# A change to a kernel

A Trainium2 kernel in raw Bass. Each change is traced through the code before it is run; then its result is given, and at the end why.

## The inputs

The reference program's inputs, by name, type and shape:

~~~text
x: float32 [625, 1024]
src: int32 [10625]
dst: int32 [10625]
edge_type_8: int32 [10625]
edge_weight: float32 [10625]
L0_gnn_W: float32 [1024, 1024]
L0_mix_Wq: float32 [1024, 1024]
L0_mix_Wk: float32 [1024, 1024]
L0_mix_Wv: float32 [1024, 1024]
L0_mix_proj: float32 [1024, 256]
L0_ffn_router_w: float32 [1024, 16]
L0_ffn_router_b: float32 [16]
L0_ffn_w_gate: float32 [16, 1024, 1408]
L0_ffn_w_up: float32 [16, 1024, 1408]
L0_ffn_w_down: float32 [16, 1408, 1024]
L0_ffn_sw_gate: float32 [1024, 1408]
L0_ffn_sw_up: float32 [1024, 1408]
L0_ffn_sw_down: float32 [1408, 1024]
L1_gnn_weight: float32 [8, 1024, 1024]
L1_gnn_root: float32 [1024, 1024]
L1_gnn_bias: float32 [1024]
L1_gnn_w_gate: float32 [2048, 1024]
L1_gnn_b_gate: float32 [1024]
L1_mix_Wqkv: float32 [1024, 3072]
L1_mix_bqkv: float32 [3072]
L1_mix_Wout: float32 [1024, 1024]
L1_mix_bout: float32 [1024]
L1_mix_omega: float32 [64, 256]
L1_ffn_w_router: float32 [1024, 8]
L1_ffn_w1: float32 [8, 1024, 64]
L1_ffn_w3: float32 [8, 1024, 64]
L1_ffn_w2: float32 [8, 64, 1024]
L1_ffn_ws1: float32 [1024, 64]
L1_ffn_ws3: float32 [1024, 64]
L1_ffn_ws2: float32 [64, 1024]
~~~

## The kernel

This version passes the check below. Parts that the changes do not touch are left out, as marked.

~~~python
import concourse.bass as bass
from concourse import mybir
ALU = mybir.AluOpType
ACT = mybir.ActivationFunctionType
F32 = mybir.dt.float32
F32R = mybir.dt.float32r
BF16 = mybir.dt.bfloat16
# ... lines 8 to 13 stand in the diff
KD = D // 128
EC = 85
NCH, NBK = 123, 40
NG, GC = 32, 3
NW = NG * GC
E0, C0, F0 = 16, 98, 1408
FB = F0 // 128
NF1 = 5
EPS = 1e-5
SLAB = 212800
UPS = ((0, 512), (512, 1024), (1024, F0))
class Sig:
    def __init__(self, nc, name, step=1):
        self.name, self.sem, self.step, self.n, self.at = name, nc.alloc_semaphore(name), step, 0, {}
    def up(self, *keys):
        self.n += self.step
        for k in keys:
            self.at[k] = self.n
        return self.sem, self.step
class Quiet:
    def matmul(self, *a, **k):
        return self
    transpose = activation = tensor_copy = tensor_tensor = tensor_scalar = scalar_tensor_tensor = matmul
    tensor_tensor_scan = tensor_reduce = reciprocal = memset = bn_stats = bn_aggr = max = max_index = matmul
    dma_start = indirect_dma_start = reg_load = nop = wait_ge = then_inc = matmul
    def snap(self, *a, **k):
# ... lines 40 to 43 left out
    def wait_ge(self, sig, *key):
        v = sig.n if not key else sig.at.get(key[0], 0) if self.counting else sig.at[key[0]]
        if v > self.had.get(sig.name, 0):
            self.e.wait_ge(sig.sem, v)
            self.had[sig.name] = v
class Banks:
# ... lines 50 to 56 left out
    def count(self):
        n = [0] * 8
        for key, got in self.group.items():
            for i, b in enumerate(got):
# ... lines 61 to 64 left out
    def take(self, key, n=1, wide=1):
        got, at = [], self.next
# ... lines 67 to 74 left out
        assert len(got) == n, key
        self.next = at
        self.need[key] = [[self.last[b + j] for j in range(wide) if self.last[b + j]] for b in got]
        for i, b in enumerate(got):
# ... lines 79 to 82 left out
    def before(self, key, i=None):
# ... lines 84 to 91 left out
    def one(self, b, rows=128, a=0, n=512):
        return self.ps[0:rows, b, a:a + n]
    def two(self, b, rows=slice(0, 128)):
        return self.ps[rows, b:b + 2, 0:H]
    def halves(self, b, rows=128):
        return [self.one(b, rows, 0, H), self.one(b + 1, rows, 0, H)]
def shares(k):
    return [(0, 112), (112, TP)] if k == TP else [(0, k)]
# ... lines 100 to 102 left out
class Weights:
# ... lines 104 to 107 left out
        self.all.append(Chunk(key, src, n, region, **how))
    def place(self, raws, rings):
        for r in range(3):
            mine = [c for c in self.all if c.region == r]
            was, held, slot = {}, {}, 0
            for i, c in enumerate(mine):
                c.raw = raws[r][i % len(raws[r])]
                c.raw_over, was[c.raw] = was.get(c.raw), c
                c.at = self.m[c.raw][:, 0:c.n]
                if c.keep:
                    c.hi, c.lo, c.over, c.slot = *c.keep, None, None
                    continue
                c.slot = rings[r][slot % len(rings[r])]
                slot += 1
                c.over, held[c.slot] = held.get(c.slot), c
                c.hi, c.lo = self.m[c.slot + "_h"][:, 0:c.n], self.m[c.slot + "_l"][:, 0:c.n]
        self.rings = rings
    def due(self, key, done):
        i = self.of[key]
        r = self.all[i].region
        end = min(i + len(self.rings[r]), len(self.all))
        while self.all[end - 1].region != r:
            end -= 1
        return self.all[done:end]
class Memory:
    def __init__(self, nc, size):
# ... lines 134 to 140 stand in the diff
def mm3(e, outs, L, Rs, start, stop):
    k = len(outs)
    for part, (l, rp) in enumerate(((L[0], 0), (L[0], 1), (L[1], 0))):
        for i in range(k):
            ins = mm(e, outs[i], l, Rs[i][rp], start and part == 0, stop and part == 2)
    return ins
def tt(e, out, x, y, op):
    return e.tensor_tensor(out, x, y, op)
def ts(e, out, x, s1, s2, op0, op1=None):
    return e.tensor_scalar(out, x, s1, s2, op0) if op1 is None else e.tensor_scalar(out, x, s1, s2, op0, op1)
def stt(e, out, x, s, y, op0, op1):
    return e.scalar_tensor_tensor(out=out, in0=x, scalar=s, in1=y, op0=op0, op1=op1)
def lo_of(e, lo, src, hi):
    return e.tensor_tensor(lo, src, hi.bitcast(F32), ALU.subtract)
def rows(ap, k):
    return ap.rearrange("p (t d) -> p t d", t=k)
def two(ap):
    return ap.rearrange("p (i n) -> p i n", i=2)
def W2(a, lo, hi, half):
    return a[lo * 128:hi * 128, half * 512:(half + 1) * 512].rearrange("(k p) c -> p k c", p=128)
class Program:
    def __init__(self, nc, a, out):
        self.nc, self.a, self.out = nc, a, out
        self.memory(nc)
        m = self.m
# ... lines 166 to 172 stand in the diff
        self.sigs = {}
        self.units = []
        self.width = {f0: 3 if f0 + 3 == FB else 2 for f0 in range(0, FB - 1, 2)}
        for f0, n in self.width.items():
            for f in range(f0, f0 + n):
                self.units += [("gate", f0, f), ("up", f0, f)]
            self.units += [("down", f0, h) for h in range(2)]
        self.x = m["x"][0:TP, :]
        self.ident, self.iota = m["cst"][:, 0:128], m["cst"][:, 128:128 + NT]
        self.weights()
        self.regs = [nc.alloc_register(mybir.EngineType.DVE, f"adj{i}") for i in range(8)]
        self.slots = [nc.alloc_register(mybir.EngineType.SP, f"slot{i}") for i in range(4)]
    def memory(self, nc):
        M = Memory(nc, SLAB)
        o = 0
        self.oR1 = o; o += 2 * 5120 * 4
        self.oR2 = o; o += 2 * 5024 * 4 + 64
        self.oR3 = o; o += 40352
        self.oX = o; o += 5120 * 4
        self.oU = o; o += 5120 * 4
        self.oW = o; o += 2 * 8192 + 3 * 4096
        self.oS = o
        m = self.m = {}
        def at(name, off, n, dt=F32):
            m[name] = M.at(name, off, n, dt)
        def pair(name, off, n):
            at(name + "_h", off, n, F32R)
            at(name + "_l", off + (n * 4 + 31) // 32 * 32, n, F32R)
        R1, R2, R3, U, W = self.oR1, self.oR2, self.oR3, self.oU, self.oW
# ... lines 202 to 213 left out
        for i in range(5):
            at(f"lnx{i}", R3 + 16384 + i * 4096, 1024)
        at("lnt0", R3 + 32160, 1024)
        at("lnt1", R3 + 36256, 1024)
        pair("proj", U, 2048)
        pair("xk", R3, 2048)
        pair("g", R3, 2048)
        pair("gq", U, 2048)
        pair("kv0", R3, 2048)
        pair("kf", R3 + 16384, 1280)
        pair("qf", R3 + 26624, 1256)
        at("hx0", R3 + 36672, 320)
        at("hx1", R3 + 37952, 320)
        at("Aw", R2, T * NT)
        pair("A", R3 + 15168, 3140)
        pair("aw", R2 + 12576, 3140)
        for i in range(5):
            at(f"od{i}", U + i * 2528, NT, F32R)
        for i in range(4):
            for j, n in enumerate(("lc", "lh", "ll")):
                at(f"{n}{i}", U + 12640 + (3 * i + j) * 512, 128, F32R)
        at("wsoh", R2, T * EC, BF16)
        at("wssc", R2 + 864, T * EC, BF16)
        at("wsmk", R2 + 1728, T * EC, BF16)
        at("wst", R2 + 2592, T * EC)
        at("soh", U, NBK * EC, BF16)
# ... lines 240 to 253 stand in the diff
        pair("xe1", R3 + 6272, KD * C0)
        pair("heT", R3 + 12544, FB * C0)
        at("eg", R3 + 21184, F0)
        at("eh", R3 + 26816, F0)
        at("sg", R3 + 32448, NT)
        at("hf", R3 + 34976, NT)
        at("rlt0", R3, NT)
        for i in range(2):
            at(f"eo{i}", U + i * 4096, 1024)
        pair("hid", U + 8192, 2 * NT)
        at("hid2_h", R1 + 37888, NT, F32R)
        at("hid2_l", R3 + 37504, NT, F32R)
        for i in range(7):
            at(f"yg{i}", R3 + i * 4096, 1024)
        for i, n in enumerate(("zk", "zq")):
            pair(n, U + i * 10048, 2 * NT)
        pair("kp0", R3, 1280)
        pair("qp0", R3 + 10240, 1256)
        pair("va", R3 + 20320, 1280)
        pair("kw0", R3 + 30560, 256)
        at("et0", R3 + 32608, 1280)
        at("rt", R3 + 37728, 640)
        at("oT", R1, 8 * NT)
        pair("kp1", R1 + 20096, 1280)
        pair("qp1", R1 + 30336, 1256)
        for k in range(KD):
            o = (U if k < 4 else R3) + (k % 4) * 5056
# ... lines 281 to 288 left out
        pair("TG", R3, 5024)
        pair("gT", R3, NF1 * NT)
        pair("cwT", R3 + 25152, NT)
        at("sel", R3 + 30208, NF1 * 128, F32R)
# ... lines 293 to 315 left out
        at("seb", B, NCH * 4)
        at("bias", B + 1984, NCH)
        at("same", B + 2496, NCH + 1)
        at("brows", B + 3008, NCH, I32)
        at("bslot", B + 3520, NCH)
# ... lines 321 to 324 left out
        at("none", B, NCH * 4)
        at("se", B, NW * 4)
        pair("sw", B + 1984, NW)
        at("off", B + 2752, NG, I32)
        at("n32", B + 2880, NBK, I32)
        at("widx", B + 3040, EC, I32)
        at("dg", B + 3392, NCH + 1, F32R)
        at("idx", B + 4000, EC, I32)
# ... lines 333 to 336 left out
        small("bkr", NCH + 1)
        at("ei", R2 + 27776, 3 * EC, I32)
# ... lines 339 to 343 left out
        assert S1 + 1024 <= o[0]
# ... lines 345 to 359 left out
        small("sgi", T * 2, I32)
        small("sdi", T * 2, I32)
        small("m5", T)
        self.small_end = o[0]
        assert o[0] <= SLAB, o[0]
    def s(self, name):
        if name not in self.sigs:
            self.sigs[name] = Sig(self.nc, name)
        return self.sigs[name]
    def landed(self, name):
        name = "landed_" + name
        if name not in self.sigs:
            self.sigs[name] = Sig(self.nc, name, 16)
        return self.sigs[name]
    def weights(self):
        a, m = self.a, self.m
        W = self.W = Weights(m)
# ... lines 377 to 520 left out
    def sync(self, e):
# ... lines 522 to 524 left out
        for i, n in enumerate(("src", "dst", "edge_type_8")):
# ... lines 526 to 530 left out
        for c in self.W.all:
            if c.key == ("Wk", 3):
                for i, j in shares(TP):
                    e.dma_start(rows(self.x, T)[i:j], a["x"].rearrange("(t p) d -> p t d", p=TP)[i:j]).then_inc(*self.landed("x").up(0))
# ... lines 535 to 549 left out
        for h in range(2):
            q.wait_ge(*self.ps.done(("w2", h), T - 1))
            for i, j in shares(TP):
                c = slice(h * 512, (h + 1) * 512)
                e.dma_start(ov[i:j, :, c], rows(self.x, T)[i:j, :, c]).then_inc(*self.landed(f"out{h}").up(0))
# ... lines 555 to 610 left out
    def t_nat(self, q, name, h, nk, lhs, ready=None, more=(), slot=None):
        group = (name, *more, h)
        if slot:
            was = self.ps.group[(name, *more, 0)]
            self.ps.held, self.ps.next = set(range(8)) - set(was), was[0]
# ... lines 616 to 638 left out
    def v_add_x1(self, q, group, h, t):
# ... lines 640 to 642 left out
        tt(q.e, self.x[:, c], self.ps.one(self.ps.group[group][t], TP), self.x[:, c], ALU.add).then_inc(*self.ps.out(group, t))
# ... lines 644 to 678 left out
    def t_count(self, q, name, nb, scan):
        e, m, ps = q.e, self.m, self.ps
        tot = scan[0:TP, EC - 1:nb * EC:EC]
        b, = ps.take(("counts", name), 1)
        for emptied in ps.before(("counts", name)):
# ... lines 684 to 687 left out
    def t_chunk_ends(self, q):
# ... lines 689 to 694 left out
        mm(e, ps.one(b, 128, 0, NCH + 1), m["ones"][0:NCH, :], m["dg"][0:NCH, :], True, True).then_inc(*self.s("sort_sums").up("chunks"))
# ... lines 696 to 715 left out
    def v_features(self, q):
        e, m, S = q.e, self.m, self.s("sorted")
# ... lines 718 to 748 left out
        off, at = m["off"][0:1, :], m["o2"][0:1, 0:NG]
# ... lines 750 to 754 left out
        ts(e, off, at, float(NT), None, ALU.mult).then_inc(*S.up("off"))
# ... lines 756 to 763 left out
    def v_rank(self, q, name, nb, bucket, soh, ssc, smk):
        e, m, S = q.e, self.m, self.s("sorted")
        q.wait_ge(S)
        tt(e, m[soh][0:TP, :].rearrange("p (b c) -> p b c", b=nb), self.iota[0:TP, 0:nb].unsqueeze(2).to_broadcast([TP, nb, EC]),
# ... lines 768 to 770 left out
    def v_ends(self, q, name, nb, size):
        e, m, ps, S = q.e, self.m, self.ps, self.s("sorted")
        nch, end, base, n32 = m["lg"][0:TP, 0:nb], m["lg"][0:TP, NBK:NBK + nb], m["pr"][0:TP, 0:nb], m["n32"][0:TP, 0:nb]
        one = m["o1"][0:TP, 0:nb]
        group = ("counts", name)
# ... lines 776 to 778 left out
        ts(e, nch, ps.one(b, TP, 64, nb), 1.0, 1.0 / size, ALU.max, ALU.mult).then_inc(*S.up())
        q.wait_ge(S)
        ts(e, n32, nch, 0.5 - 0.5 / size, None, ALU.add).then_inc(*S.up())
# ... lines 782 to 786 left out
        tt(e, nch, end, nch, ALU.subtract).then_inc(*S.up())
        q.wait_ge(S)
        ts(e, nch, nch, float(size), -1.0, ALU.mult, ALU.add).then_inc(*S.up())
        q.wait_ge(S)
        tt(e, base, ps.one(b, TP, 0, nb), nch, ALU.add).then_inc(*ps.out(group))
        q.wait_ge(*ps.done(group))
        return end, base
    def v_positions(self, q, name, a, b, base, pos):
        e, m, S = q.e, self.m, self.s("sorted")
# ... lines 796 to 799 left out
        tt(e, st, of(ssc), base[:, a:b].unsqueeze(2).to_broadcast([TP, b - a, EC]), ALU.add).then_inc(*S.up())
        q.wait_ge(S)
        tt(e, st, st, of(soh), ALU.mult).then_inc(*S.up())
# ... lines 803 to 805 left out
        e, S = q.e, self.s("sorted")
# ... lines 807 to 817 left out
    def v_sort(self, q, step):
        e, m, S = q.e, self.m, self.s("sorted")
        typf, bk, blk = (m[n][0:TP, :] for n in ("typf", "bk", "blk"))
        if step == 0:
# ... lines 822 to 824 left out
            e.memset(m["smk"][0:TP, 0:NBK * EC:EC], 0.0).then_inc(*S.up())
            stt(e, bk, typf, float(T), blk, ALU.mult, ALU.add).then_inc(*S.up())
            self.v_rank(q, "related", NBK, bk, "soh", "ssc", "smk")
        if step == 1:
            self.ends = self.v_ends(q, "related", NBK, 128)
        if step == 2:
            self.v_positions(q, "related", 0, NBK // 2, self.ends[1], bk)
        if step == 3:
            self.v_positions(q, "related", NBK // 2, NBK, self.ends[1], blk)
            q.wait_ge(S)
            tt(e, bk, bk, blk, ALU.add).then_inc(*S.up())
            self.v_index(q, bk, blk, NCH, m["idx"], "idx")
        if step == 4:
            cl = m["o2"][0:NCH, 0:NBK]
            q.wait_ge(self.landed("bcol"), 0)
            ts(e, cl, m["lg"][0:NCH, NBK:2 * NBK], m["bcol"][0:NCH, 33:34], None, ALU.is_le).then_inc(*S.up())
            q.wait_ge(S)
            e.tensor_reduce(m["m5"][0:NCH, 0:1], cl, AX, ALU.add).then_inc(*S.up())
            q.wait_ge(S)
            ts(e, m["dg"][0:NCH, :], self.ident[0:NCH, 0:NCH + 1], m["m5"][0:NCH, 0:1], None, ALU.mult).then_inc(*S.up("chunk ends"))
        if step == 5:
            q.wait_ge(self.s("sort_sums"), "chunks")
            e.tensor_copy(m["bkr"], self.ps.one(self.ps.group["chunks"][0], 128, 0, NCH + 1)).then_inc(*self.ps.out("chunks"))
    def p_sort(self, q):
# ... lines 849 to 861 left out
        for c in range(EC):
            to = bass.IndirectOffsetOnAxis(ap=m["widx"][0:TP, c:c + 1].bitcast(U32), axis=0)
            e.indirect_dma_start(self.d_wedges, to, m["dat"][0:TP, 4 * c:4 * c + 4], None).then_inc(*self.landed("weighted_edges").up(c))
        q.wait_ge(self.landed("weighted_edges"), EC - 1)
        e.dma_start(m["se"], wedges).then_inc(*self.landed("sorted_edges").up(0))
    def p_scatter(self, q, part):
        q.wait_ge(self.s("sorted"), "idx")
        for c in range(part * 10, min(part * 10 + 10, EC)):
            to = bass.IndirectOffsetOnAxis(ap=self.m["idx"][0:TP, c:c + 1].bitcast(U32), axis=0)
            q.e.indirect_dma_start(self.d_edges, to, self.m["dat"][0:TP, 4 * c:4 * c + 4], None).then_inc(*self.landed("edges").up(c))
# ... lines 872 to 896 left out
    def a_norm(self, q, L, t):
        q.wait_ge(self.s("normalized"), (L, t))
        q.e.activation(rows(self.m["nat_h"][0:TP, :], T)[:, t, :], self.layernorm_of(L)[0][t], ACT.Copy).then_inc(*self.s("norm_high").up((L, t)))
# ... lines 900 to 915 left out
    def v_layernorm(self, q, L):
        e, m, ps = q.e, self.m, self.ps
        buf, keep = self.layernorm_of(L)
        S = self.s("deviation")
        x = rows(self.x, T)
# ... lines 921 to 932 left out
        tt(e, r1, r2, r2, ALU.mult).then_inc(*S.up())
        q.wait_ge(S)
        tt(e, r1, r1, r0, ALU.mult).then_inc(*S.up())
# ... lines 936 to 938 left out
        tt(e, rs, r2, r1, ALU.mult).then_inc(*S.up())
        nh, nl = rows(m["nat_h"][0:TP, :], T), rows(m["nat_l"][0:TP, :], T)
# ... lines 941 to 943 left out
        e.memset(Th[:, :, N:NT].bitcast(I32), 0)
        e.memset(Tl[:, :, N:NT].bitcast(I32), 0)
        def norm(t):
# ... lines 947 to 951 left out
            ts(e, buf[t], x[:, t, :], m["mv"][0:TP, 2 * t:2 * t + 1], rs[:, t:t + 1], ALU.subtract, ALU.mult).then_inc(*self.s("normalized").up((L, t)))
        def norm_low(t):
            q.wait_ge(self.s("norm_high"), (L, t))
            lo_of(e, nl[:, t, :], buf[t], nh[:, t, :]).then_inc(*self.s("norm_low").up((L, t)))
# ... lines 956 to 986 left out
    def t_mix0(self, q):
        e, m, ps = q.e, self.m, self.ps
        S = self.s("mix0_sums")
# ... lines 990 to 1005 left out
        for k in range(KD):
# ... lines 1007 to 1009 left out
            for t in range(T):
                c = slice(t * D + k * 128, t * D + (k + 1) * 128)
                R = [(m["kf_h"][0:TP, t * 256:(t + 1) * 256], m["kf_l"][0:TP, t * 256:(t + 1) * 256])]
                ins = mm3(e, [ps.one(b, 128, 0, 256)], (m["nat_h"][0:TP, c], m["nat_l"][0:TP, c]), R, t == 0, t == T - 1)
# ... lines 1014 to 1022 left out
        self.t_count(q, "related", NBK, m["ssc"])
# ... lines 1024 to 1094 left out
    def spread(self, h, t):
        c = slice(t * D + h * 512, t * D + (h + 1) * 512)
        return self.m["nat_h"][0:TP, c], self.m["nat_l"][0:TP, c]
# ... lines 1098 to 1169 left out
    def t_adjacency(self, q):
        e, m, ps = q.e, self.m, self.ps
        for g in range(NG):
            outs = self.t_pair(q, ("weight", g))
            for c in range(g * GC, (g + 1) * GC):
                od = m[f"od{c % 5}"]
                q.wait_ge(self.s("targets"), c)
                for j, n in enumerate(("lh", "ll")):
# ... lines 1178 to 1199 left out
    def v_adjacency(self, q):
        e, m, ps, regs = q.e, self.m, self.ps, self.regs
        for g in range(NG):
            for c in range(g * GC + 5, min(g * GC + 8, NW)):
                self.v_targets(q, c)
            if g % 8 == 0:
                q.wait_ge(self.s("sorted"), "off")
                e.reg_load(regs, m["off"][0:1, g:g + 8])
# ... lines 1208 to 1213 left out
            o = two(m["Aw"][0:TP, bass.ds(v, NT)])
            tt(e, o, ps.two(ps.group["weight", g][0], slice(0, TP)), o, ALU.add).then_inc(*ps.out(("weight", g)))
# ... lines 1216 to 1243 left out
    def v_spread(self, q):
# ... lines 1245 to 1248 left out
        for t in range(T):
            for h in range(2):
# ... lines 1251 to 1253 left out
                tt(e, self.x[:, c], ps.one(ps.group["agg", t][h], TP), self.x[:, c], ALU.add).then_inc(*ps.out(("agg", t), h))
# ... lines 1255 to 1303 left out
    def v_route(self, q, R, step):
        e, m, ps, S = q.e, self.m, self.ps, self.s("routed")
# ... lines 1306 to 1322 left out
        if step == 2:
# ... lines 1324 to 1327 left out
            tt(e, lg, lg, wide(m5), ALU.subtract).then_inc(*S.up((R, "shifted")))
        if step == 3:
# ... lines 1330 to 1334 left out
            tt(e, pr, pr, wide(m5), ALU.mult).then_inc(*S.up())
# ... lines 1336 to 1341 left out
        if step == 4:
# ... lines 1343 to 1346 left out
            for k, n in enumerate(("o1", "o2")):
                o = m[n][0:TP, 0:T * ne].rearrange("p (t e) -> p t e", t=T)
                tt(e, o, iot, i8f[:, :, k:k + 1].to_broadcast([TP, T, ne]), ALU.is_equal).then_inc(*S.up((R, "best")))
# ... lines 1350 to 1357 left out
    def v_chosen(self, q):
        e, m, S = q.e, self.m, self.s("routed")
# ... lines 1360 to 1368 left out
        tt(e, v2, v8[:, :, 0:2], m5.unsqueeze(2).to_broadcast([TP, T, 2]), ALU.mult).then_inc(*S.up())
        tt(e, m["cb"][0:TP, :], m["o1"][0:TP, :], m["o2"][0:TP, :], ALU.add).then_inc(*S.up((0, "chosen")))
    def v_places(self, q, step):
        e, m, ps, S = q.e, self.m, self.ps, self.s("routed")
        pf, wi, sd, sg, sdp = (m[n][0:TP, :] for n in ("pos", "wi", "sd", "sg_", "sdp"))
        r3 = lambda z: z.rearrange("p (t k) -> p t k", t=T)
        if step == 6:
            q1, pos = m["q1"][0:TP, :], r3(pf)
            q.wait_ge(self.s("place_sums"), 0)
            for k, n in enumerate(("o1", "o2")):
                q.wait_ge(S)
                tt(e, q1, ps.one(ps.group["places"][0], TP, 0, 80), m[n][0:TP, :], ALU.mult).then_inc(*ps.out("places", 0, k))
                q.wait_ge(*ps.done("places", 0, k))
                e.tensor_reduce(pos[:, :, k], q1.rearrange("p (t e) -> p t e", t=T), AX, ALU.add).then_inc(*S.up())
        if step == 7:
# ... lines 1384 to 1391 left out
            tt(e, sd, sg, sdp, ALU.subtract).then_inc(*S.up())
            q.wait_ge(S)
            tt(e, sd, sd, wi, ALU.mult).then_inc(*S.up())
            q.wait_ge(S)
            tt(e, sd, sd, sdp, ALU.add).then_inc(*S.up())
            q.wait_ge(S)
            e.tensor_copy(m["sdi"][0:TP, :], sd).then_inc(*S.up("to"))
# ... lines 1399 to 1403 left out
            tt(e, m["vs"][0:TP, :], m["vs"][0:TP, :], wi, ALU.mult).then_inc(*S.up("share"))
        if step > 7:
# ... lines 1406 to 1409 left out
            tt(e, self.x[:, c], self.x[:, c], m["xn"][0:TP, c], ALU.add).then_inc(*self.s("x_plus_xn").up(t))
# ... lines 1411 to 1441 left out
    def v_unit(self, q, i):
# ... lines 1443 to 1446 left out
        elif kind == "up":
# ... lines 1448 to 1453 left out
            tt(e, two(m["hf"]), ps.two(ps.group["swu", z][0]), two(m["sg"]), ALU.mult).then_inc(*ps.out(("swu", z)))
# ... lines 1455 to 1504 left out
    def t_up(self, q, n, x):
# ... lines 1506 to 1511 left out
        for k in range(KD):
            hi, lo = self.t_chunk(q, (n, x, k))
            L = tuple(self.m[f"xe{x % 2}_{j}"][:, k * C0:(k + 1) * C0] for j in "hl")
            ins = mm3(q.e, [ps.one(bs[i], C0, 0, b - a) for i, (a, b) in enumerate(UPS)], L, [(hi[:, a:b], lo[:, a:b]) for a, b in UPS],
# ... lines 1516 to 1540 left out
    def a_experts(self, q):
# ... lines 1542 to 1554 left out
        for x in range(E0 + 1):
            if x < E0:
                for k in range(KD):
                    self.a_high(q, ("wg", x, k))
                for i, (a, b) in enumerate(UPS):
# ... lines 1560 to 1672 left out
    def v_product(self, q, x, i):
# ... lines 1674 to 1679 left out
        tt(q.e, m["eh"][0:C0, a:b], ps.one(ps.group["wu", x][i], C0, 0, b - a), m["eg"][0:C0, a:b], ALU.mult).then_inc(*ps.out(("wu", x), i))
# ... lines 1681 to 1690 left out
    def p_experts(self, q):
        e, m = q.e, self.m
        q.wait_ge(self.s("routed"), "to")
        q.wait_ge(self.landed("no_tokens"), 0)
        for i in range(2 * T):
            q.wait_ge(self.s("normalized"), (1, i // 2))
            to = bass.IndirectOffsetOnAxis(ap=m["sdi"][0:TP, i:i + 1].bitcast(U32), axis=0)
            e.indirect_dma_start(self.ei[:, :], to, m["xn"][0:TP, (i // 2) * D:(i // 2 + 1) * D], None).then_inc(*self.landed("placed").up(i))
# ... lines 1699 to 1711 left out
        for i in range(2 * T):
            if i > 6:
                q.wait_ge(self.s("combined"), i - 7)
            of = bass.IndirectOffsetOnAxis(ap=m["sgi"][0:TP, i:i + 1].bitcast(U32), axis=0)
            e.indirect_dma_start(m[f"yg{i % 7}"][0:TP, :], None, self.eo[:, :], of).then_inc(*self.landed(f"gathered{i % 7}").up(i))
    def p_keep(self, q):
        e, m, ps = q.e, self.m, self.ps
        for i, (n, b) in enumerate((("nh", "nat_h"), ("nl", "nat_l"), ("th", "T_h"), ("tl", "T_l"))):
# ... lines 1720 to 1726 left out
            for f, g in shares(k):
                e.dma_start(self.d[n][f:g, 0:r], m[b][f:g, 0:r].bitcast(F32)).then_inc(*self.landed("kept_norm").up(i))
    def om(self, s, a, b):
        return tuple(self.m["om_" + j][:, s * 256 + a:s * 256 + b] for j in "hl")
    def blocks(self):
        keys = [("Wout", h, i) for h in range(2) for i in range(4)] + [("root", o) for o in range(KD)]
        n = 0
        for b, key in enumerate(keys):
            size = 10 if b < 8 else 8
            yield b, key, [c for c in range(n - 8, n + size - 8) if 0 <= c < NCH]
            n += size
    def tally_halves(self, c):
        ps = self.ps
        if c + 8 < 80:
            return [(i, slice(i * H, (i + 1) * H), ps.one(ps.group["tally", c][i], 128, 0, H)) for i in range(2)]
        return [(0, slice(0, NT), ps.two(ps.group["tally", c][0]))]
    def t_tally(self, q, slot):
        m, ps = self.m, self.ps
        c = slot - 8
        if not 0 <= c < NCH:
            return
        if slot < 80:
            bs = ps.take(("tally", c), 2)
        else:
            b, = ps.take(("tally", c), 1, 2)
            bs = [b, b + 1]
        for emptied in ps.before(("tally", c)):
            q.wait_ge(*emptied)
        q.wait_ge(self.s("chunk_sources"), c)
        q.wait_ge(self.s("chunk_signs"), c)
        for h in range(2):
            ins = mm(q.e, ps.one(bs[h], 128, 0, H), m[f"blc{c % 5}"], m[f"bod{c % 8}"][:, h * H:(h + 1) * H], True, True)
        ins.then_inc(*self.s("tallied").up(c))
    def a_signs(self, q, chunks):
        m = self.m
        for c in chunks:
            q.wait_ge(self.s("chunk_bias"), 0)
            if c > 7:
                q.wait_ge(self.s("tallied"), c - 8)
# ... lines 1766 to 1775 stand in the diff
                for j, _, _ in self.tally_halves(c - 1):
                    q.wait_ge(*ps.done(("tally", c - 1), j))
                ins = stt(q.e, shape(acc[:, cut]), shape(was[:, cut]), m["same"][:, c:c + 1], src, ALU.mult, ALU.add)
            else:
                q.wait_ge(self.s("attended"), 7)
                ins = q.e.tensor_copy(acc[:, cut], src)
            ins.then_inc(*ps.out(("tally", c), i))
    def v_slots(self, q):
        e, m, S = q.e, self.m, self.s("slots")
        bkr, nxt = m["bkr"][:, 0:NCH], m["bkr"][:, 1:NCH + 1]
        same, slot = m["same"], m["bslot"]
        q.wait_ge(self.s("feature_low"), ("q", 7, 1))
        e.memset(same[:, 0:1], 0.0).then_inc(*S.up())
        tt(e, same[:, 1:NCH + 1], bkr, nxt, ALU.is_equal).then_inc(*S.up())
        stt(e, slot, self.iota[:, 0:NCH], float(NBK + 1), bkr, ALU.add, ALU.subtract).then_inc(*S.up())
        q.wait_ge(S)
        tt(e, slot, slot, same[:, 1:NCH + 1], ALU.mult).then_inc(*S.up())
        q.wait_ge(S)
        tt(e, slot, slot, bkr, ALU.add).then_inc(*S.up())
        q.wait_ge(S)
        ts(e, m["brows"], slot, 128.0, None, ALU.mult).then_inc(*S.up("rows"))
        q.wait_ge(self.landed("chunks_again"), 0)
        ts(e, m["bias"], m["seb"].rearrange("p (c f) -> p c f", f=4)[:, :, 1], -1.0, -0.5, ALU.mult, ALU.add).then_inc(*self.s("chunk_bias").up(0))
    def p_tallies(self, q):
        e, m = q.e, self.m
        seb = m["seb"].rearrange("p (c f) -> p c f", f=4)
        q.wait_ge(self.s("feature_low"), ("q", 7, 1))
        q.wait_ge(self.landed("edges"), EC - 1)
        e.dma_start(m["seb"], self.d_edges.rearrange("(p c) f -> p (c f)", p=128)).then_inc(*self.landed("chunks_again").up(0))
        q.wait_ge(self.landed("chunks_again"), 0)
        for c in range(NCH):
            if c > 4:
                q.wait_ge(self.s("tallied"), c - 5)
# ... lines 1809 to 1815 stand in the diff
            q.wait_ge(self.s("high"), c.key)
            lo_of(q.e, c.lo, c.at, c.hi).then_inc(*self.s("low_by_gpsimd").up(c.key))
    def s_store_tallies(self, q, chunks):
        e, m = q.e, self.m
        for c in chunks:
            q.wait_ge(self.s("slots"), "rows")
            e.reg_load(self.slots[c % 4], m["brows"][0:1, c:c + 1])
# ... lines 1823 to 1829 stand in the diff
        q.wait_ge(*self.T_ready(2))
        self.t_trn(q, ("qkv", 8))
        self.t_trn(q, ("qkv", 0))
        for p in range(8):
            self.t_keys(q, p, 0)
            self.t_queries(q, p, 0)
            if p:
                self.t_attend(q, p - 1, 1)
            self.t_trn(q, ("qkv", 16 + p))
            self.t_keys(q, p, 1)
            bs = ps.take(("v", p), 2)
            for emptied in ps.before(("v", p)):
                q.wait_ge(*emptied)
            q.wait_ge(*ps.done(("qkv", 16 + p)))
            vf = m["oT"][:, 7 * NT:8 * NT]
            for t in range(T):
                ins = e.transpose(ps.one(bs[t // 4], TP, (t % 4) * 128, 128), vf[:, t * TP:(t + 1) * TP], self.ident)
            ins.then_inc(*self.s("turned_values").up(p))
            if p < 7:
                self.t_trn(q, ("qkv", 9 + p))
            self.t_queries(q, p, 1)
            self.t_values(q, p, 0)
            if p < 7:
                self.t_trn(q, ("qkv", 1 + p))
            self.t_turn_values(q, p, 0)
            self.t_values(q, p, 1)
# ... lines 1856 to 1859 left out
        self.t_nat(q, "Wout", 0, KD, oh, lambda k: (self.s("out_low"), k), slot=0)
        self.t_nat(q, "Wout", 1, KD, oh, slot=40)
    def t_keys(self, q, p, s):
# ... lines 1863 to 1871 left out
        ins.then_inc(*self.s("attention_sums").up(key))
    def t_queries(self, q, p, s):
# ... lines 1874 to 1882 left out
        ins.then_inc(*self.s("attention_sums").up(key))
    def t_values(self, q, p, s):
# ... lines 1885 to 1896 left out
        ins.then_inc(*self.s("attention_sums").up(key))
    def t_turn_values(self, q, p, s):
# ... lines 1899 to 1906 left out
        ins.then_inc(*self.s("attention_sums").up(key))
    def t_attend(self, q, p, s):
# ... lines 1909 to 1917 left out
        ins.then_inc(*self.s("attention_sums").up(key))
# ... lines 1919 to 1928 left out
    def a_feature(self, q, kind, p, s):
        e, m, ps = q.e, self.m, self.ps
        dst, cut, et = self.feature_of(kind, p, s)
        q.wait_ge(self.s("attention_sums"), (kind, p, s))
        q.wait_ge(self.s("z_low") if s == 0 else self.s("feature_low"), ("z" + kind, p) if s == 0 else (kind, p, 0))
        if p:
            q.wait_ge(self.s("attention_sums"), ("kv" if kind == "k" else "out", p - 1, s))
        elif s:
            q.wait_ge(self.landed("kept_norm"), 3)
        for i, (c, src) in enumerate(self.pieces(kind, p, s)):
# ... lines 1939 to 1943 left out
        dst, cut, et = self.feature_of(kind, p, s)
# ... lines 1945 to 1966 left out
    def v_z(self, q, nm, p):
# ... lines 1968 to 1971 left out
        if p:
            q.wait_ge(self.s("attention_sums"), (nm[1], p - 1, 1))
# ... lines 1974 to 1977 left out
    def a_attention(self, q):
# ... lines 1979 to 1985 left out
        for p in range(8):
# ... lines 1987 to 1995 left out
            else:
                q.wait_ge(self.landed("kept_norm"), 3)
            e.activation(two(vf), ps.two(ps.group["qkv", 16 + p][0]), ACT.Identity, bias=m["bcol"][:, 40 + p:41 + p]).then_inc(*ps.out(("qkv", 16 + p)))
            self.a_feature(q, "k", p, 1)
            for i in range(2):
                hi, _, src = self.va(p, i)
                q.wait_ge(self.s("turned_values"), p)
                if p:
                    q.wait_ge(self.s("attention_sums"), ("kv", p - 1, 1))
# ... lines 2005 to 2030 left out
    def a_part(self, q, k):
        q.wait_ge(self.s("attended"), 6 if k < 4 else 7)
        q.wait_ge(self.s("attention_sums"), ("q", 7, 1) if k < 4 else ("out", 7, 1))
        q.e.activation(self.m[f"oh{k}"], self.m["oT"][:, k * NT:(k + 1) * NT], ACT.Copy).then_inc(*self.s("out_high").up(k))
    def v_part(self, q, k):
        q.wait_ge(self.s("out_high"), k)
        lo_of(q.e, self.m[f"ol{k}"], self.m["oT"][:, k * NT:(k + 1) * NT], self.m[f"oh{k}"]).then_inc(*self.s("out_low").up(k))
    def a_kvf(self, q, p, s):
        q.wait_ge(self.s("attention_sums"), ("kv", p, s))
        if p:
            q.wait_ge(self.s("attention_sums"), ("kw", p - 1, s))
        q.e.activation(self.m[f"kvf{s}"], self.ps.one(self.ps.group["kv", p, s][0], 128, 0, 256), ACT.Copy).then_inc(*self.ps.out(("kv", p, s)))
    def a_kw(self, q, p, s):
        q.wait_ge(self.s("attention_sums"), ("kw", p, s))
        if p:
            q.wait_ge(self.s("attention_sums"), ("out", p - 1, s))
# ... lines 2047 to 2050 left out
    def a_out(self, q, p, s):
        num = (slice(0, 64), slice(64, 128))[s]
        q.wait_ge(self.s("attention_sums"), ("out", p, s))
        q.wait_ge(self.landed("kept_norm"), 3)
        q.e.activation(two(self.m["oT"][num, p * NT:(p + 1) * NT]), self.ps.two(self.ps.group["out", p, s][0], num), ACT.Copy).then_inc(*self.ps.out(("out", p, s), 0, "num"))
    def v_out(self, q, p, s):
        num, den = ((slice(0, 64), slice(64, 128)), (slice(64, 128), slice(0, 64)))[s]
        rt = two(self.m["rt"][:, 0:NT])
        q.wait_ge(self.s("attention_sums"), ("out", p, s))
# ... lines 2060 to 2062 left out
    def v_tail(self, q, p):
# ... lines 2064 to 2071 left out
        tt(q.e, o, o, rt, ALU.mult).then_inc(*self.s("attended").up(p))
    def v_attention(self, q):
# ... lines 2074 to 2076 left out
        for i, (j, v) in enumerate((("h", 1.0), ("l", 0.0))):
# ... lines 2078 to 2130 left out
            ins = mm3(q.e, outs, (hi[:, c], lo[:, c]), self.Tk(k), k == 0, k == KD - 1)
        ins.then_inc(*self.s("product").up(key))
    def counts(self, r):
        return self.m["A_" + "hl"[r % 2]]
    def t_count_in(self, q, r):
        m = self.m
        outs = self.t_pair(q, ("in", r))
        q.wait_ge(self.s("ones_again"), 0)
        for s in range(T):
            q.wait_ge(self.s("counts"), r if r else (0, s))
            for i in range(2):
                ins = mm(q.e, outs[i], m["ones"][0:TP, :], self.counts(r)[0:TP, s * NT + i * H:s * NT + (i + 1) * H], s == 0, s == T - 1)
        ins.then_inc(*self.s("counted_in").up(r))
    def t_sums(self, q, r):
        e, m = q.e, self.m
        q.wait_ge(self.landed("norm_by_nodes"), 1)
        for k in range(KD):
            outs = self.t_pair(q, (("agg", r), k))
            for s in range(T):
                q.wait_ge(self.s("counts"), r)
                c = slice(s * D + k * 128, s * D + (k + 1) * 128)
                for j in "hl":
                    for i in range(2):
                        ins = mm(e, outs[i], m["nat_" + j][0:TP, c], self.counts(r)[0:TP, s * NT + i * H:s * NT + (i + 1) * H],
                                 s == 0 and j == "h", s == T - 1 and j == "l")
            ins.then_inc(*self.s("aggregated").up((("agg", r), k)))
# ... lines 2157 to 2168 stand in the diff
            if not b:
                self.a_signs(q, blocks[0][2])
            ahead = blocks[b + 1][2] if b < 15 else []
            self.a_signs(q, ahead[:8])
            if b > 7:
                self.a_root(q, b - 8)
            self.a_signs(q, ahead[8:])
        for r in range(8):
            for k in range(KD):
                q.wait_ge(*ps.done((("agg", r), k)))
                q.wait_ge(self.s("aggregated"), (("agg", r), k))
                e.activation(m["T_h"][:, k * NT:(k + 1) * NT], m[f"ta{k % 2}"], ACT.Copy).then_inc(*self.s("mean_high").up((r, k)))
            if r == 7:
                for i, (n, b) in enumerate((("th", "TG_h"), ("tl", "TG_l"))):
                    q.wait_ge(self.s("mean_high"), (7, KD - 1))
                    q.wait_ge(self.s("mean_low"), (7, KD - 1))
                    e.dma_start(m[b].bitcast(F32), self.d[n][:, 0:5024]).then_inc(*self.landed("norm_turned").up(i))
            for o in range(KD):
                self.a_high(q, ("rel", r, o))
                if r == 7:
                    q.wait_ge(*ps.done(("rel", 7, o)))
                    e.activation(m["uT_h"][:, o * NT:(o + 1) * NT], ua[:, o * NT:(o + 1) * NT], ACT.Copy).then_inc(*self.s("u_high").up(o))
    def a_root(self, q, o):
        m, ps = self.m, self.ps
        q.wait_ge(self.s("product"), ("root", o))
        q.wait_ge(self.s("product"), ("Wout", 1, 3))
        q.e.activation(two(m["ua"][:, o * NT:(o + 1) * NT]), ps.two(ps.group["root", o][0]), ACT.Identity, bias=m["bcol"][:, 16 + o:17 + o]).then_inc(*ps.out(("root", o)))
    def v_over(self, q, r):
        m, ps = self.m, self.ps
        q.wait_ge(self.s("counted_in"), r)
        if r:
            q.wait_ge(*ps.done((("agg", r - 1), KD - 1)))
        else:
            q.wait_ge(self.s("product"), ("Wout", 1, 3))
        ts(q.e, two(m["icnt"]), ps.two(ps.group["in", r][0]), 2.0, None, ALU.max).then_inc(*ps.out(("in", r)))
        q.wait_ge(*ps.done(("in", r)))
        q.e.reciprocal(m["icnt"], m["icnt"]).then_inc(*self.s("over_count").up(r))
    def v_mean(self, q, r, k):
        m, ps = self.m, self.ps
        q.wait_ge(self.s("aggregated"), (("agg", r), k))
        q.wait_ge(self.s("over_count"), r)
        if r or k > 1:
            was = (r, k - 2) if k > 1 else (r - 1, KD - 2 + k)
# ... lines 2212 to 2219 stand in the diff
        c = slice(k * NT, (k + 1) * NT)
        q.wait_ge(self.s("mean_high"), (r, k))
        lo_of(q.e, m["T_l"][:, c], m[f"ta{k % 2}"], m["T_h"][:, c]).then_inc(*self.s("mean_low").up((r, k)))
    def v_relations(self, q):
        e, m, ps = q.e, self.m, self.ps
        ua = m["ua"]
        for b, key, chunks in self.blocks():
            if b == 9:
                q.wait_ge(self.s("attention_sums"), ("out", 7, 1))
                e.memset(m["ones"].bitcast(F32), 1.0).then_inc(*self.s("ones_again").up(0))
            if b == 8:
                for t in range(T):
                    self.v_add_x1(q, ("Wout", 1), 1, t)
            for i in range(max(len(chunks), 5)):
                if b == 4 and i < T:
                    self.v_add_x1(q, ("Wout", 0), 0, i)
                if i < len(chunks):
                    self.v_tally(q, chunks[i])
                if i == 4:
# ... lines 2239 to 2244 stand in the diff
                    self.v_mean(q, r, k)
                if k:
                    self.v_mean_low(q, r, k - 1)
            for o in range(KD):
                key = ("rel", r, o)
                self.v_low(q, key)
                uo = two(ua[:, o * NT:(o + 1) * NT])
                q.wait_ge(self.s("product"), key)
                q.wait_ge(*ps.done(("rel", r - 1, o) if r else ("root", o)))
                tt(e, uo, ps.two(ps.group[key][0]), uo, ALU.add).then_inc(*ps.out(key))
                if r == 7:
# ... lines 2256 to 2281 stand in the diff
            outs = self.t_pair(q, ("z", o))
            for part, nm in enumerate(("uT", "TG")):
                key = ("zgate", o, part)
                hi, lo = self.t_chunk(q, key)
                if part:
                    q.wait_ge(self.landed("norm_turned"), 1)
                for k in range(KD):
                    if not part:
                        q.wait_ge(self.s("u_low"), k)
                    c = slice(k * 128, (k + 1) * 128)
                    ins = mm3(e, outs, (hi[:, c], lo[:, c]), self.Tk(k, nm), part == 0 and k == 0, part == 1 and k == KD - 1)
                ins.then_inc(*self.s("product").up(key))
            if o:
                self.t_back(q, o - 1)
        self.t_back(q, KD - 1)
    def t_back(self, q, o):
        ps = self.ps
        bs = ps.take(("back", o), 2)
        for emptied in ps.before(("back", o)):
            q.wait_ge(*emptied)
        q.wait_ge(self.s("gated"), o)
        for t in range(T):
            ins = q.e.transpose(ps.one(bs[t // 4], TP, (t % 4) * 128, 128), self.m[f"t3{o % 2}"][:, t * TP:(t + 1) * TP], self.ident)
        ins.then_inc(*self.s("back").up(o))
    def a_gate(self, q):
        e, m, ps = q.e, self.m, self.ps
# ... lines 2308 to 2319 left out
    def v_gate(self, q):
# ... lines 2321 to 2323 left out
        for o in range(KD):
# ... lines 2325 to 2332 left out
            tt(e, t2, m["TG_h"][:, c].bitcast(F32), m["TG_l"][:, c].bitcast(F32), ALU.add).then_inc(*G.up())
            q.wait_ge(G)
            q.wait_ge(self.s("tanh"), o)
            tt(e, t1, t1, t2, ALU.subtract).then_inc(*G.up())
            q.wait_ge(G)
            q.wait_ge(*ps.done(("z", o)))
            tt(e, t1, t1, t0, ALU.mult).then_inc(*G.up())
# ... lines 2340 to 2346 left out
    def v_back(self, q, o):
        ps = self.ps
        bs = ps.group["back", o]
        xv = rows(self.x, T)[:, :, o * 128:(o + 1) * 128]
        q.wait_ge(self.s("back"), o)
        q.wait_ge(*self.xd)
        tt(q.e, xv[:, 0:4, :], ps.one(bs[0], TP).rearrange("p (t c) -> p t c", t=4), xv[:, 0:4, :], ALU.add).then_inc(*ps.out(("back", o), 0))
        tt(q.e, xv[:, 4, :], ps.one(bs[1], TP, 0, 128), xv[:, 4, :], ALU.add).then_inc(*ps.out(("back", o), 1))
# ... lines 2355 to 2376 left out
    def t_weigh(self, q, j):
# ... lines 2378 to 2382 left out
        for i in range(2):
            for jj, n in enumerate(("cwT_h", "cwT_l")):
# ... lines 2385 to 2411 left out
    def v_ffn(self, q):
        e, m, ps = q.e, self.m, self.ps
        q.wait_ge(self.s("back"), KD - 1)
        e.memset(m["cwT_h"][:, N:NT].bitcast(I32), 0)
        e.memset(m["cwT_l"][:, N:NT].bitcast(I32), 0)
# ... lines 2417 to 2419 left out
        for j in range(NF1):
# ... lines 2421 to 2432 left out
            tt(e, g, ps.two(ps.group["w3", j][0]), two(m["sa"]), ALU.mult).then_inc(*ps.out(("w3", j)))
            for i in self.weighed(j):
# ... lines 2435 to 2437 left out
                tt(e, two(g), ps.two(ps.group["cwj", i][0]), two(g), ALU.mult).then_inc(*ps.out(("cwj", i)))
# ... lines 2439 to 2444 left out
    def v_weighted(self, q):
        e, m, S = q.e, self.m, self.s("routed")
# ... lines 2447 to 2453 left out
        tt(e, o1, o1, o2, ALU.add).then_inc(*S.up())
# ... lines 2455 to 2500 left out
def kernel(**inputs):
# ... lines 2502 to 2507 left out
    for name, v in _arrays(inputs).items():
        arrays[f"in_{name}"] = v
        args[name] = nc.dram_tensor(f"in_{name}", v.shape, _mybir.dt.from_np(v.dtype), kind="ExternalInput").ap()
    out = nc.dram_tensor("out_0", (N, D), F32, kind="ExternalOutput").ap()
# ... lines 2512 to 2514 left out
~~~

## The check

Each version is built for the chip and then run in the instruction-level simulator with its race detector on. The run must end, and the outputs must be finite and agree with the reference within bounds. A version can fail by a data race, a semaphore race, a deadlock, NaN or inf, wrong values, a read of memory that it has not written, or a refusal by the build. The simulator fills memory that was never written with NaN and refuses most reads of bytes that still belong to an earlier tile. The race detector takes semaphore waits and drains, with what follows from them, as order. Queue order serves between TensorE's matmuls and transposes, except in the row-tile case below; on another engine it does not order a compute instruction's write after an earlier compute instruction's read, whatever the distance. It also counts as data races, when nothing orders them, two engines on one PSUM bank and 32-partition quadrant, reads included; two matmuls from different row tiles of one tiling mode into one bank and quadrant; and two Pool instructions in which different Q7 cores both read or both write the same 16 partitions, the cores being counted from each operand's start partition. A wait on an engine's compute instruction covers its earlier compute instructions. Most reads of SBUF or PSUM bytes last written under another tensor's name are refused, padding included.

## Change 1, to the kernel above

~~~diff
--- before.py
+++ after.py
@@ -8,6 +8,7 @@
 I32 = mybir.dt.int32
 U32 = mybir.dt.uint32
 U16 = mybir.dt.uint16
+I16 = mybir.dt.int16
 AX = mybir.AxisListType.X
 N, D, T, TP = 625, 1024, 5, 125
 NT, H = 628, 314
@@ -134,7 +135,7 @@
         self.nc, self.base, self.size = nc, (nc.sbuf_base + 31) // 32 * 32, size
         nc.alloc_sbuf_tensor("slab", [128, size // 4], F32)
     def at(self, name, off, n, dt=F32):
-        assert off % 32 == 0 and off + n * (2 if dt in (BF16, U16) else 4) <= self.size, (name, off, n)
+        assert off % 32 == 0 and off + n * (2 if dt in (BF16, U16, I16) else 4) <= self.size, (name, off, n)
         return self.nc.alloc_sbuf_tensor_at(name, [128, n], dt, offset=self.base + off)[:, :]
 def mm(e, out, l, r, start, stop):
     return e.matmul(out, l, r, start=start, stop=stop, skip_group_check=True)
@@ -166,7 +167,7 @@
         self.d = {n: nc.dram_tensor("scr_" + n, (128, 5120), F32).ap() for n in ("nh", "nl", "th", "tl")}
         self.d_wedges = nc.dram_tensor("scr_wedges", (128 * NW, 4), F32).ap()
         self.d_edges = nc.dram_tensor("scr_edges", (128 * NCH, 4), F32).ap()
-        self.d_adj = nc.dram_tensor("scr_adj", ((NBK + 1 + NCH) * 128, NT), F32).ap()
+        self.d_adj = nc.dram_tensor("scr_adj", ((NBK + 1 + NCH) * 128, NT), I16).ap()
         self.ei = nc.dram_tensor("scr_ei", (E0 * C0 + 2 * N, D), F32).ap()
         self.eo = nc.dram_tensor("scr_eo", (E0 * C0, D), F32).ap()
         self.ps = Banks(nc)
@@ -240,14 +241,15 @@
         at("ssc", U + 6816, NBK * EC, BF16)
         at("smk", U + 13632, NBK * EC, BF16)
         at("st1", U + 13632, NBK // 2 * EC)
-        for i in range(4):
-            at(f"acc{i}", R3 + 20224 + i * 2528, NT)
+        for i in range(7):
+            at(f"acc{i}", R3 + 20224 + i * 1280, NT, I16)
         for i in range(7):
             at(f"bod{i}", R3 + 30336 + i * 1280, NT, BF16)
         for i in range(4):
             at(f"blc{i}", R3 + 39296 + i * 256, 128, BF16)
-        at("steps", R3, T * NT)
-        at("icnt", R3 + 12576, NT)
+        for i in range(2):
+            at(f"steps{i}", R3 + i * 6304, T * NT, I16)
+        at("icnt", R3 + 12608, NT)
         at("xn", R1, 5120)
         at("xin", R1, 1024)
         pair("xe0", R3, KD * C0)
@@ -1766,10 +1768,10 @@
             q.e.activation(m[f"bod{c % 8}"], self.iota, ACT.Sign, bias=m["bias"][:, c:c + 1]).then_inc(*self.s("chunk_signs").up(c))
     def v_tally(self, q, c):
         m, ps = self.m, self.ps
-        acc, was = m[f"acc{c % 4}"], m[f"acc{(c - 1) % 4}"]
+        acc, was = m[f"acc{c % 7}"], m[f"acc{(c - 1) % 7}"]
         q.wait_ge(self.s("tallied"), c)
-        if c > 3:
-            q.wait_ge(self.landed(f"tally{c % 4}"), c - 4)
+        if c > 6:
+            q.wait_ge(self.landed(f"tally{c % 7}"), c - 7)
         for i, cut, src in self.tally_halves(c):
             shape = two if len(src.shape) == 3 else (lambda z: z)
             if c:
@@ -1809,7 +1811,16 @@
             else:
                 q.wait_ge(self.s("attended"), 7)
                 q.wait_ge(self.s("chunk_bias"), 0)
+            if c in (64, 72):
+                self.p_back(q, c == 72)
             e.tensor_scalar(m[f"blc{c % 5}"], self.iota[:, 0:128], seb[:, c, 0:1], None, ALU.is_equal).then_inc(*self.s("chunk_sources").up(c))
+    def p_back(self, q, i):
+        n, b = (("nh", "nat_h"), ("nl", "nat_l"))[i]
+        q.wait_ge(self.s("attention_sums"), ("out", 7, 1))
+        q.wait_ge(self.s("out_low"), 7)
+        q.wait_ge(self.landed("kept_norm"), 3)
+        for f, g in shares(TP):
+            q.e.dma_start(self.m[b][f:g, :].bitcast(F32), self.d[n][f:g, :]).then_inc(*self.landed("norm_by_nodes").up(i))
     def p_low(self, q, key):
         c = self.W.all[self.W.of[key]]
         if c.pool:
@@ -1823,7 +1834,7 @@
             v = e.snap(self.slots[c % 4], min_val=0, max_val=(NBK + NCH) * 128)
             for i, _, _ in self.tally_halves(c):
                 q.wait_ge(*self.ps.done(("tally", c), i))
-            e.dma_start(self.d_adj[bass.ds(v, 128), :], m[f"acc{c % 4}"]).then_inc(*self.landed(f"tally{c % 4}").up(c))
+            e.dma_start(self.d_adj[bass.ds(v, 128), :], m[f"acc{c % 7}"]).then_inc(*self.landed(f"tally{c % 7}").up(c))
     def t_attention(self, q):
         e, m, ps = q.e, self.m, self.ps
         q.wait_ge(*self.low(("om", 0)))
@@ -2157,12 +2168,7 @@
     def a_relations(self, q):
         e, m, ps = q.e, self.m, self.ps
         ua = m["ua"]
-        for i, (n, b) in enumerate((("nh", "nat_h"), ("nl", "nat_l"))):
-            q.wait_ge(self.s("attention_sums"), ("out", 7, 1))
-            q.wait_ge(self.s("out_low"), 7)
-            q.wait_ge(self.landed("kept_norm"), 3)
-            for f, g in shares(TP):
-                e.dma_start(m[b][f:g, :].bitcast(F32), self.d[n][f:g, :]).then_inc(*self.landed("norm_by_nodes").up(i))
+        q.wait_ge(self.landed("kept_norm"), 3)
         blocks = list(self.blocks())
         for b, key, _ in blocks:
             self.a_high(q, key)
@@ -2212,8 +2218,7 @@
             q.wait_ge(self.s("mean_high"), was)
             q.wait_ge(self.s("mean_low"), was)
         else:
-            for i in range(4):
-                q.wait_ge(self.landed(f"tally{i}"), NCH - 1 - (NCH - 1 - i) % 4)
+            self.all_stored(q)
         tt(q.e, two(m[f"ta{k % 2}"]), ps.two(ps.group[("agg", r), k][0]), two(m["icnt"]), ALU.mult).then_inc(*ps.out((("agg", r), k)))
     def v_mean_low(self, q, r, k):
         m = self.m
@@ -2239,6 +2244,8 @@
                     self.v_low(q, key)
         self.xd = ps.done(("Wout", 1), T - 1)
         for r in range(8):
+            if r == 0:
+                self.v_counts(q, 0)
             self.v_over(q, r)
             for k in range(KD + 1):
                 if k < KD:
@@ -2256,26 +2263,38 @@
                     c = slice(o * NT, (o + 1) * NT)
                     q.wait_ge(self.s("u_high"), o)
                     lo_of(e, m["uT_l"][:, c], ua[:, c], m["uT_h"][:, c]).then_inc(*self.s("u_low").up(o))
+                if o == 2 and r < 7:
+                    self.v_counts(q, r + 1)
     def p_relations(self, q):
         e, m = q.e, self.m
         q.wait_ge(self.s("product"), ("Wout", 1, 3))
-        for i in range(4):
-            q.wait_ge(self.landed(f"tally{i}"), NCH - 1 - (NCH - 1 - i) % 4)
-        for r in range(2):
-            e.memset(self.counts(r)[0:TP, NT - 1:T * NT:NT].bitcast(I32), 0).then_inc(*self.s("counts").up())
-        steps = rows(m["steps"], T)
+        self.all_stored(q)
         for t in range(T):
-            e.dma_start(steps[:, t, :], self.d_adj[t * 128:(t + 1) * 128, :]).then_inc(*self.landed(f"steps{t}").up(0))
-        for t in range(T):
-            q.wait_ge(self.landed(f"steps{t}"), 0)
-            e.tensor_tensor(rows(self.counts(0), T)[:, t, 0:NT - 1], steps[:, t, 1:NT], steps[:, t, 0:NT - 1], ALU.subtract).then_inc(*self.s("counts").up((0, t), 0))
+            e.dma_start(rows(m["steps0"], T)[:, t, :], self.d_adj[t * 128:(t + 1) * 128, :]).then_inc(*self.landed(f"steps_of_block{t}").up(0))
         for r in range(1, 8):
-            q.wait_ge(self.s("counts"), r - 1)
-            e.dma_start(steps, self.d_adj[r * T * 128:(r + 1) * T * 128, :].rearrange("(s p) n -> p s n", p=128)).then_inc(*self.landed("steps").up(r))
-            q.wait_ge(self.landed("steps"), r)
+            if r > 1:
+                q.wait_ge(self.s("counts"), r - 2)
+            self.p_steps(q, r)
+    def v_counts(self, q, r):
+        m = self.m
+        steps, to = rows(m[f"steps{r % 2}"], T), rows(self.counts(r), T)
+        if r == 0:
+            self.all_stored(q)
+            for i in range(2):
+                q.e.memset(self.counts(i)[0:TP, NT - 1:T * NT:NT].bitcast(I32), 0)
+            for t in range(T):
+                q.wait_ge(self.landed(f"steps_of_block{t}"), 0)
+                tt(q.e, to[:, t, 0:NT - 1], steps[:, t, 1:NT], steps[:, t, 0:NT - 1], ALU.subtract).then_inc(*self.s("counts").up((0, t), 0))
+        else:
+            q.wait_ge(self.landed(f"steps{r % 2}"), r)
             if r > 1:
                 q.wait_ge(self.s("aggregated"), (("agg", r - 2), KD - 1))
-            e.tensor_tensor(rows(self.counts(r), T)[:, :, 0:NT - 1], steps[:, :, 1:NT], steps[:, :, 0:NT - 1], ALU.subtract).then_inc(*self.s("counts").up(r))
+            tt(q.e, to[:, :, 0:NT - 1], steps[:, :, 1:NT], steps[:, :, 0:NT - 1], ALU.subtract).then_inc(*self.s("counts").up(r))
+    def p_steps(self, q, r):
+        q.e.dma_start(rows(self.m[f"steps{r % 2}"], T), self.d_adj[r * T * 128:(r + 1) * T * 128, :].rearrange("(s p) n -> p s n", p=128)).then_inc(*self.landed(f"steps{r % 2}").up(r))
+    def all_stored(self, q):
+        for i in range(7):
+            q.wait_ge(self.landed(f"tally{i}"), NCH - 1 - (NCH - 1 - i) % 7)
     def t_gate(self, q):
         e, m, ps = q.e, self.m, self.ps
         for o in range(KD):
~~~

### Trace

1. The hunks, in order.
 - `I16` is added, and the `Memory.at` size rule counts it as 2 bytes.
 - `d_adj` goes from F32 to I16, with the same shape.
 - `acc0..3` (F32, stride 2528, R3+20224) become `acc0..6` (I16, stride 1280). `steps` (F32 at R3) becomes `steps0/1` (I16 at R3 and R3+6304). `icnt` moves from R3+12576 to R3+12608.
 - `v_tally` runs modulo 7, and waits on `tally{c%7}`.
 - `p_tallies` calls `p_back` at c=64 and 72. That loads nat_h/nat_l from Pool and increments `norm_by_nodes`.
 - `s_store_tallies` stores modulo 7.
 - `a_relations` loses the two loads and keeps one wait.
 - `v_mean` uses `all_stored`.
 - `v_relations` calls `v_counts(0)` before r=0 and `v_counts(r+1)` after o==2.
 - `p_relations` only issues loads; the subtraction moves to Vector.

2. Space. `acc6` starts at 20224+7680=27904 and ends at 27904+1256=29160, below `bod0` at 30336. Each start is a multiple of 32, since 1280=40*32 and 20224=632*32. `steps0` takes 5*628*2=6280 bytes, ending below 6304=197*32. `steps1` ends at 6304+6280=12584, below 12608=394*32. `icnt` ends at 12608+2512=15120, below `A` at R3+15168. The region fits.

3. Overlap of `A` with `acc`. `pair("A", R3+15168, 3140)`: A_h covers 15168..27728, and A_l starts at 15168+12576=27744 (12560 rounded up to 32 is 12576) and ends at 40304. A_h covers acc0..5 (acc5 spans 26624..27880), and A_l covers the rest of acc5, acc6 and bod/blc up to 40304. So A may be written only after all stores have landed, and after the matmuls have read bod and blc. `v_counts(0)` calls `all_stored`. It waits for `tally{i}` at `NCH-1-(NCH-1-i)%7`, NCH-1=122. For i=0: 122%7=3, so 119, and 119%7=0. For i=3: 119%7=0, so 122, and 122%7=3. For i=6: 116%7=4, so 118, and 118%7=6. The seven values 119,120,121,122,116,117,118 are each the last chunk of their slot. A landed store follows the tally of its chunk, which follows the matmul on bod/blc. The store of 122 therefore covers all reads of bod and blc.

4. Can `tally{i}` be met by mixed increments? One semaphore per slot, with two stores of one slot in flight only if store c+7 is issued before store c has landed. Store c+7 waits on `ps.done(("tally",c+7),i)`, which is Vector's write, which waited for `tally{c%7}` at c. In order. The `landed` semaphore step is 16, with one DMA per key. Clean.

5. Vector memset in `v_counts(0)`: `q.e.memset(self.counts(i)[0:TP, NT-1:T*NT:NT].bitcast(I32), 0)` carries no increment. Columns 627 + k*628 of A_h and A_l are zero. Who reads them? `t_count_in` reads 0..627 after `("counts",(0,t))`. The subtractions write 0:627 only, on the same engine after the memsets. The check states that a wait on an engine's compute instruction covers its earlier compute instructions. For r=0, `tt` at t=0 increments by `up((0,t),0)`, so the wait for counts 1 covers both memsets. Closes.

6. The counts numbering. Before, two memset increments came first. Now: (0,t) values are 1..5 and key 0 is 5 (the last overwrite), r=1 is 6, and so on. Every increment is from Vector, in one queue. `t_sums` waits `("counts", r)`, and for r=0 that is 5. `p_relations` waits `counts` r-2: r=2 waits 0, correct since steps0 has then been read. r=1 has no wait, and steps1 is fresh.

7. dtype: `tensor_tensor` with I16 inputs and an F32R output of differences. Internally fp32, small integers; the output is rounded to F32R. The former output was F32R too. What is held in acc? Tallies are made from `ACT.Sign` values with blc one-hot, so each sum lies within ±128 per chunk, carried across chunks by `same`. An accumulated sum for a related bucket is bounded by the edge count, 85*125=10625, which is below 32767. Are the sums integers? The bias is `-s-0.5`, so sign is ±1 and never 0. The matmul sums are integers. The step difference across a column is 2 per edge, so `icnt` uses max(…,2.0). Cast exact.

8. The `stt` in `v_tally` has I16 in0 `was`, an F32 scalar pointer and an F32 PSUM in1, writing I16. One PSUM input is allowed. VectorE reads I16 and converts to fp32; the Trainium skill's Vector page states fp32 internal arithmetic with integer operands converted. The I16 halves `acc[:, 314:628]` begin at byte 628, a multiple of 2. Legal.
 The case c=0 uses `tensor_copy` from PSUM F32 to I16. Legal.

9. v_tally reading `was`: its predecessor's write is waited for by `ps.done(("tally",c-1),j)`. Slot (c-1)%7 is not rewritten until c+6. The WAR between the read at c and the write at c+6: the same engine's queue does not order it by itself, but each step waits on the previous tally's completion, so it follows. Also the first use of each acc slot, c≤6, must follow earlier users of R3+20224.. . c=0 waits `attended` 7. Previous occupants include `va` (20320..) and `kw0` (30560..). `va` is read by TensorE in the kv sums. Slot layout for acc4..6 now occupies 25344..29160, the same bytes as the old acc2/acc3 (25280..30336). Chain of c≥1 goes through c=0's completion, so the new slots inherit its order.
 Does c=0's own wait cover va? `attended` 7 comes from Vector after `("out",7,s)`, and kv precedes out on TensorE. Closes.

10. `steps0/1` at R3..12584: the DMA waits `product` ("Wout",1,3) and `all_stored`. The old `steps` spanned R3..12560. The additional bytes 12560..12584 were formerly a gap plus the head of old `icnt`. `icnt` is now to 15120 rather than 15088. Occupants oh/ol (R3+(k%4)*5056, up to 20224) are read by Wout, covered by `product`. v_over at r=0 waits the same product. Closes. Rows: the DMA fills 128 partitions and the subtraction reads all 128, all I16.

11. `d_adj` rows: written at `brows`. Rows of blocks 0..39 not written would have been NaN before; any zero source for empty blocks would be in left-out lines. A deadline: if a zero fill of d_adj exists in the left-out lines it would need an I16 source, unless it is issued from GpSimd, whose DMAs can cast. `v_ends` uses max(…,1), so every bucket has at least one chunk and `none` covers d_edges. All 40 are then written by chunks, the last one of each bucket taking row `bkr`. Does the store order matter? Slots for non-last chunks go to NBK+1+c-type rows, distinct. Good.

12. `p_back` neighbours: c=64 waits `("out",7,1)`, `out_low` 7 and `kept_norm` 3. Deadlock question: `out_low` 7 comes from `v_part` on Vector; does it need tally 64+? c=64 is tallied at slot 72, in block 7 (slots 70..79). `out_low` 7 is needed by the first Wout half at k=7, slot 35, so it precedes. Pool is thus not held. The target nat_h/nat_l: R2/R1 locations are hidden, and former waits are identical. The removed Activation loads also ran before `a_high`; now the kept wait there remains only `kept_norm`, dropping `("out",7,1)` and `out_low` 7 for Activation.

13. Do later Activation instructions need them? `a_high` writes wt chunk hi slots with their own over-waits; `a_signs` writes `bod` at R3+30336.., occupied earlier by qp/`kw0`/`et0`/`rt`/`va` tail. `a_signs` waits `chunk_bias` 0 only. `bod0..6` covers 30336..39296, `bod7` is elsewhere. `kw0` (30560) is read by TensorE for ("out",7,0), `et0` (32608..37728) by Vector, `rt` (37728..40288) by Vector in v_tail p=7. `chunk_bias` comes from `v_slots`, on Vector, waiting `feature_low ("q",7,1)`, which precedes out 7. So does anything order `a_signs` c=0 after out 7's matmuls reading kw0? Lines 1766 are preceded by the a_signs part: "c>7 waits tallied". Activation's own earlier instructions: `a_out(7,1)` waits `attention_sums ("out",7,1)`, and `a_part` k=4..7 waits `attended` 7 and ("out",7,1). Activation executes `a_part` before `a_relations` since Wout needs `oh`; q.wait_ge even skips waits already `had`. So both survive: `rt` via `attended` 7, `kw0` via `out`. `out_low` 7 guards only `oT`/oh bytes read by Vector: oT is R1..20096 and oh at U or R3 up to 20224. Activation's writes hit `ua` after `product` ("Wout",1,3), and `T_h` after mean work. Chunk hi slots have their own waits. Closes.

14. Race on `ones`/`icnt` on Vector: `v_over` r=1 rewrites icnt after `done(agg 0,7)`. Unchanged.
 WAR on counts: `v_counts(r+1)` waits `aggregated ((agg,r-1),7)` for r+1≥2; for counts(1)=A_l first use, it follows `all_stored`. `counted_in` for r-1 was issued before on TensorE in order, so the wait on the later matmul covers it. Deadlock: Vector at r, o=2 waits `landed steps`, from Pool waiting counts r-1, already issued. TensorE's t_count_in(r+1) may come early in its queue, between rel products of r. If `t_count_in(r+1)`/`t_sums(r+1)` stood before the rel r products for o≤2, Vector's o=0..2 would wait on product and hang; that order is in left-out lines, and the placement after o==2 suggests TensorE puts counts after some o.

15. `steps` reload WAR: Pool waits `counts` r-2, Vector's read of the same slot. Loads of `steps{r%2}` use one semaphore each in order: r+2's DMA follows counts r, which followed r's landing. `steps0` first uses keys 2,4,6; `steps1` 1,3,5,7. The `steps_of_block{t}` semaphores are distinct. No mixed increment. `norm_by_nodes` though gets four DMAs (two shares each) on one semaphore; `t_sums` waits for key 1, the total 64, so all must land. Clean.

16. Pool `p_back` between tensor_scalars: the SWDGE queue also carries only `seb`, long landed. Remaining Pool operands avoid PSUM. The old Pool subtraction and memsets are gone, and A's writers are all Vector.

17. Weighing. No certain fault was found. The riskiest new access is `v_counts(0)` overwriting acc/bod bytes, closed by `all_stored` on 116..122. The next is the dropped Activation waits before `a_signs`, closed by `a_part`'s `attended` and `("out",7,1)`. Residual risk lies in TensorE's unprinted order against `v_counts(r+1)`. The forecast is a pass.

Verdict before the run: it passes the check (chance of passing: 72 in 100).

### Result

The version passed the check. It also gave the right result on a Trainium2 chip.

## Why change 1 passed

A near version failed with a data race:

~~~text
RaceCondition: Single-core race (core 0)
WRITE(steps1_146) without proper synchronization with prior op WRITE(steps0_145) that updates landed_steps_of_block4 to 16, but this WRITE only waited on landed_steps_of_block4 >= 0. Both are SDMA packets (numbered per (queue, engine) ring, over the whole run, in the order their producers registered them): prior is packets on SWDGE queue 0 (qPoolDynamic) engines 0,1,2,3,4,5,6,7,8,9,10,11,12,13,14,15 (#224 on engine 0); current is packets on SWDGE queue 0 (qPoolDynamic) engines 0,1,2,3,4,5,6,7,8,9,10,11,12,13,14,15 (#225 on engine 0): same ring (engine 0), but no packet from #224 up to (not inc [cut]
[cut]
~~~

From that version to this one:

~~~diff
--- before.py
+++ after.py
@@ -249,6 +249,6 @@
             at(f"blc{i}", R3 + 39296 + i * 256, 128, BF16)
         for i in range(2):
-            at(f"steps{i}", R3 + i * 6288 // 32 * 32, T * NT, I16)
-        at("icnt", R3 + 12576, NT)
+            at(f"steps{i}", R3 + i * 6304, T * NT, I16)
+        at("icnt", R3 + 12608, NT)
         at("xn", R1, 5120)
         at("xin", R1, 1024)
~~~

The tightest spot is the pair of step buffers. `p_relations` issues five loads into `steps0`, then for r=1 goes straight to `self.p_steps(q, r)`, because `if r > 1:` skips the only wait. Nothing orders the first `steps1` load after the `steps0` loads, so the two must not share a byte.

One buffer holds 5*628*2 = 6280 bytes. `at(f"steps{i}", R3 + i * 6304, T * NT, I16)` puts `steps1` at R3+6304, 24 bytes past the end of `steps0`.

In the near version `i * 6288 // 32 * 32` rounds down to 6272. Block 4 of `steps0` fills 5024..6280, so its last 8 bytes (columns 624 to 627) were also the first 8 of `steps1`. The message names that pair: WRITE(steps1_146) against WRITE(steps0_145), the one that raises `landed_steps_of_block4` to 16, both on the Pool's SWDGE ring. The deciding rule comes from the message and the Trainium skill's DMA page: sharing a ring does not order two DMAs' writes; a wait for the first one's full completion count does.

`icnt` had to move too: `steps1` now ends at 12584, past the near version's `icnt` start of 12576, and `icnt` at 12608..15120 stays below `A` at 15168. What the near version would do on the chip is not run.

The trace in hindsight. The forecast was right. Step 2 decided it: 6280 bytes below 6304, `steps1` ending at 12584 below `icnt`. Step 6 found the load that leans on it, "r=1 has no wait, and steps1 is fresh", without linking the two.

Step 16 is false in "carries only `seb`": `p_scatter` also issues 85 indirect scatters on the Pool queue, and `p_tallies` waits for them with `self.landed("edges"), EC - 1`, so the conclusion stands.

Two occupants are also misnamed. Step 9 lists `kw0` under the `acc` tiles, but it starts at R3+30560, past the end of `acc6` at 29160. Step 13 lists `qp` under the `bod` tiles, but `qp0` ends at R3+20288 and `qp1` starts at R1+30336, in another region. An occupant too many only adds an order to check, so neither slip changes the forecast.

Steps 9, 11, 13 and 14 leaned on left-out lines: the readers of `va`, the rows that get written, Activation's order, and TensorE's order. The pass settles those doubts for this run, step 14's possible hang among them; the chip run gave the right result.

To carry over. When a buffer is split in two so that a second DMA can start without waiting for the first, compare the rounded start of the second with the byte end of the first, and recheck the neighbour that the rounding pushes.
